# A change to a kernel

A Trainium2 kernel in Tile for eight cores. Each change is traced through the code before it is run; then its result is given, and at the end why.

## The inputs

From the reference program:

~~~python
kernel_name = 'mk_adj_ffn_d1_adj_r2_c0cf47'
_drawn_inputs = setup_float32
def setup_float32(seed: int=0):
    np.random.seed(seed)
    _w = jnp.asarray
    def _rec_inputs():
        import jax
        import jax.numpy as jnp
        _gk = jax.random.key(0)
        x = 7.22e-05 + 1 * jax.random.normal(jax.random.fold_in(_gk, 1), (64, 128, 512), jnp.float32)
        _a = jax.random.bernoulli(jax.random.fold_in(_gk, 2), 0.125, (64, 128, 128))
        _a = jnp.logical_or(_a, jnp.swapaxes(_a, -1, -2))
        _a = jnp.logical_or(_a, jnp.eye(128, dtype=bool))
        _af = _a.astype(jnp.float32)
        _af = _af * jax.random.uniform(jax.random.fold_in(_gk, 3), (64, 128, 128), jnp.float32, 0.05, 4.42607)
        adj = _af
        return (x, adj)
    x, adj = _rec_inputs()
    def _L0_gnn_setup():
        import jax, jax.numpy as jnp
        import numpy as np
        NUM_HEADS = 16
        key = jax.random.key(0)
        ks = jax.random.split(key, 7)
        B, N, D = (16, 256, 512)
        return {'x': jax.random.normal(ks[0], (B, N, D), dtype=jnp.float32), 'spatial_encoding': jax.random.normal(ks[1], (B, N, N), dtype=jnp.float32), 'edge_encoding': jax.random.normal(ks[2], (B, N, N), dtype=jnp.float32), 'Wq': jax.random.normal(ks[3], (D, D), dtype=jnp.float32) * D ** (-0.5), 'Wk': jax.random.normal(ks[4], (D, D), dtype=jnp.float32) * D ** (-0.5), 'Wv': jax.random.normal(ks[5], (D, D), dtype=jnp.float32) * D ** (-0.5), 'Wo': jax.random.normal(ks[6], (D, D), dtype=jnp.float32) * D ** (-0.5)}
    _L0_gnn_all = _L0_gnn_setup()
    _L0_gnn_in = {k: v for k, v in _L0_gnn_all.items() if k in ('Wq', 'Wk', 'Wv', 'Wo')}
    del _L0_gnn_all
    def _L0_ffn_setup():
        import jax, jax.numpy as jnp
        import numpy as np
        B, S, D, E, K = (4, 1024, 512, 8, 2)
        EPS, W_THRES, TEMP = (0.0001, 0.1, 1.0)
        key = jax.random.key(0)
        k1, k2, k3, k4, k5 = jax.random.split(key, 5)
        x = jax.random.normal(k1, (B, S, D), dtype=jnp.float32)
        gate_W = jax.random.normal(k2, (D, E), dtype=jnp.float32) * 0.02
        gate_b = jnp.zeros((E,), dtype=jnp.float32)
        expert_W = jax.random.normal(k3, (E, D, D), dtype=jnp.float32) * 0.02
        expert_b = jnp.zeros((E, D), dtype=jnp.float32)
        return {'x': x, 'gate_W': gate_W, 'gate_b': gate_b, 'expert_W': expert_W, 'expert_b': expert_b}
    _L0_ffn_all = _L0_ffn_setup()
    _L0_ffn_in = {k: v for k, v in _L0_ffn_all.items() if k in ('gate_W', 'gate_b', 'expert_W', 'expert_b')}
    del _L0_ffn_all
    return {'x': x, 'adj': adj, 'L0_gnn_Wq': _L0_gnn_in['Wq'], 'L0_gnn_Wk': _L0_gnn_in['Wk'], 'L0_gnn_Wv': _L0_gnn_in['Wv'], 'L0_gnn_Wo': _L0_gnn_in['Wo'], 'L0_ffn_gate_W': _L0_ffn_in['gate_W'], 'L0_ffn_gate_b': _L0_ffn_in['gate_b'], 'L0_ffn_expert_W': _L0_ffn_in['expert_W'], 'L0_ffn_expert_b': _L0_ffn_in['expert_b']}
def setup_float32(seed=0):
    import zlib
    import numpy as np
    out = dict(_drawn_inputs(seed))
    spreads = {'L0_ffn_gate_b': (0.0, 0.1), 'L0_ffn_expert_b': (0.0, 0.1)}
    factors = {}
    for name, (base, spread) in spreads.items():
        noise = np.random.default_rng([zlib.crc32(name.encode()), seed]).standard_normal(out[name].shape)
        drawn = base * np.exp(spread * noise) if base else spread * noise
        out[name] = jnp.asarray(drawn.astype(out[name].dtype))
    for name, factor in factors.items():
        out[name] = (out[name] * factor).astype(out[name].dtype)
    return out
def setup_inputs():
    return {k: jnp.asarray(v).astype(jnp.bfloat16) for k, v in setup_float32(0).items()}
~~~

## The kernel

This version passes the check below.

~~~python
from contextlib import nullcontext
import numpy as np
import ml_dtypes
from concourse import mybir
import concourse.bass as bass
from concourse.libnrt import (
    PhysicalAddress,
    get_dma_mask_from_physical,
    logical_to_physical_core_id,
)
BF = mybir.dt.bfloat16
F32 = mybir.dt.float32
U32 = mybir.dt.uint32
ALU = mybir.AluOpType
ACT = mybir.ActivationFunctionType
AX = mybir.AxisListType
ENG = mybir.EngineType
NB = 8
I32 = mybir.dt.int32
G0, GN = 1, 4
CAP = 4
FIT = 2
EPS = 1e-4
WTH = 0.1
def input_shard_spec():
    m = ("core_a", "core_b", "hbm")
    return {"x": (m, None, None), "adj": (m, None, None)}
def kernel(tc, ins, outs):
    nc = tc.nc
    out = outs[0]
    x, adj = ins["x"], ins["adj"]
    pid_sp = nc.sync.partition_id()
    is0 = pid_sp == 0
    bf = ml_dtypes.bfloat16
    ident_np = np.eye(128, dtype=np.float32).astype(bf)
    sel_np = np.zeros((128, 4, 128), np.float32)
    for i in range(4):
        for g in range(4):
            sel_np[32 * i + g, g, :] = 1.0
    blk_np = np.zeros((128, 32), np.float32)
    for p in range(128):
        blk_np[p, p % 32] = 2.0
    const_d = nc.inline_tensor(np.concatenate([ident_np, blk_np.astype(bf)], axis=1))
    sel_d = nc.inline_tensor(sel_np.reshape(128, 512).astype(bf))
    selc_np = np.zeros((128, 4, 128), np.float32)
    for i in range(2):
        for q in range(4):
            selc_np[36 * i + q, q, :] = 1.0
    selc_d = nc.inline_tensor(selc_np.reshape(128, 512).astype(bf))
    tri_d = nc.inline_tensor(np.concatenate(
        [np.triu(np.ones((128, 128), np.float32), 1), np.ones((128, 128), np.float32)],
        axis=1).astype(bf))
    cf_d = nc.inline_tensor(
        np.tile((128.0 * CAP * np.arange(8)).astype(np.float32), (128, 1)))
    xd = nc.dram_tensor("xd", [8 * CAP * 128, 512], BF)
    yd = nc.dram_tensor("yd", [8 * CAP * 128, 512], BF)
    with (
        tc.tile_pool(name="cst", bufs=1) as cst,
        tc.tile_pool(name="sb", bufs=2) as sb,
        tc.tile_pool(name="small", bufs=2) as sm,
        tc.tile_pool(name="psS", bufs=1, space=bass.MemoryType.PSUM) as psS,
        tc.tile_pool(name="psB", bufs=1, space=bass.MemoryType.PSUM) as psB,
    ):
        const = cst.tile([128, 160], BF, name="const")
        sel_t = cst.tile([128, 512], BF, name="sel")
        xs = [cst.tile([128, 2, 512], BF, name=f"xs{p}") for p in range(4)]
        adjs = cst.tile([128, NB, 128], BF, name="adjs")
        adjR = [cst.tile([128, 4, 4, 128], BF, name=f"adjR{h}") for h in range(2)]
        adjT = [None] * NB
        adjTa = cst.tile([128, 4, 3, 128], BF, name="adjTa")
        adjTb = cst.tile([128, 4, 4, 128], BF, name="adjTb")
        adT = nc.dram_tensor("adT", [128, 896], BF)
        wraw = [cst.tile([128, 4, 512], BF, name=f"wraw{i}") for i in range(4)]
        wT = [cst.tile([128, 4, 512], BF, name=f"wT{i}") for i in range(4)]
        ew = cst.tile([128, 4, 8 * 512], BF, name="ew")
        warm = cst.tile([128, 512], BF, name="warm")
        tri = cst.tile([128, 256], BF, name="tri")
        reg0 = cst.tile([128, 8], F32, name="reg0")
        cum = [cst.tile([128, 8], BF, name=f"cum{i}") for i in range(GN)]
        w2s = cst.tile([128, GN, 2], F32, name="w2s")
        pos = cst.tile([128, GN, 2], U32, name="pos")
        flag = cst.tile([128, 1], I32, name="flag")
        xb = [cst.tile([128, 512], F32, name=f"xb{i}") for i in range(GN)]
        recv = nc.dram_tensor("recv", [NB + 1, 7, 128, 512], BF)
        ebp = cst.tile([128, 512], BF, name="ebp")
        selc_t = cst.tile([128, 512], BF, name="selc")
        cbp = [cst.tile([128, 4, 32], BF, name=f"cbp{i}") for i in range(2)]
        gw = cst.tile([128, 4, 8], BF, name="gw")
        gb = cst.tile([128, 8], BF, name="gb")
        xnT = [cst.tile([128, 4, 256], BF, name=f"xnT{p}") for p in range(4)]
        QT = [cst.tile([128, 4, 256], BF, name=f"QT{p}") for p in range(4)]
        KT = [cst.tile([128, 4, 256], BF, name=f"KT{p}") for p in range(4)]
        V = [cst.tile([128, 16, 33], BF, name=f"V{b}") for b in range(NB)]
        negm = [cst.tile([128, 4, 32], BF, name=f"negm{i}") for i in range(2)]
        iota8 = cst.tile([128, 8], F32, name="iota8")
        nhalf = cst.tile([128, 2], F32, name="nhalf")
        order = ["B0", "B1", "B2", "B3"]
        held = set()
        def bank(shape=(128, 512), dt=F32, hold=False):
            t = next(q for q in order if q not in held)
            order.remove(t)
            order.append(t)
            if hold:
                held.add(t)
            return psB.tile(list(shape), dt, name=t.lower(), tag=t), t
        def release(t):
            held.discard(t)
            order.remove(t)
            order.append(t)
        ident = const[:, 0:128]
        blk = const[:, 128:160].unsqueeze(1).to_broadcast([128, 4, 32])
        sel = sel_t[:].rearrange("p (g m) -> p g m", g=4)
        selc = selc_t[:].rearrange("p (q m) -> p q m", q=4)
        W = [ins["L0_gnn_Wq"], ins["L0_gnn_Wk"], ins["L0_gnn_Wv"], ins["L0_gnn_Wo"]]
        xr = x.rearrange("(p b) n d -> p n b d", b=2)
        def wload(eng, i):
            eng.dma_start(wraw[i][:], W[i].rearrange("(c p) d -> p c d", p=128))
        nc.vector.memset(warm[:], 0.0)
        nc.gpsimd.memset(nhalf[:], -0.5)
        nc.gpsimd.memset(ebp[64:96, :], 0.0)
        wq = W[0].rearrange("(c p) d -> p c d", p=128)
        nc.sync.dma_start(xs[0][:, 0, :], xr[0][:, 0, :])
        nc.scalar.dma_start(xs[0][:, 1, :], xr[0][:, 1, :])
        nc.sync.dma_start(const[:], const_d[:, :])
        nc.sync.dma_start(wraw[0][:, 2:4, :], wq[:, 2:4, :])
        nc.scalar.dma_start(wraw[0][:, 0:2, :], wq[:, 0:2, :])
        for c in (0, 2):
            nc.sync.dma_start(wraw[1][:, c:c + 2, :],
                              W[1].rearrange("(c p) d -> p c d", p=128)[:, c:c + 2, :])
        nc.sync.dma_start(xs[1][:], xr[1])
        nc.sync.dma_start(adjs[:], adj.rearrange("b n m -> n b m"))
        wload(nc.sync, 2)
        def adj_rows(batches):
            for b in batches:
                for i in range(4):
                    nc.sync.dma_start(
                        adjR[b // 4][32 * i:32 * i + 32, :, b % 4, :],
                        adj[b].rearrange("(j r) m -> r j m", j=4))
        def late_loads():
            adj_rows(range(1, 4))
            nc.sync.dma_start(gw[:], ins["L0_ffn_gate_W"].rearrange("(c p) e -> p c e", p=128))
            nc.sync.dma_start(gb[:], ins["L0_ffn_gate_b"].rearrange("(o e) -> o e", o=1).to_broadcast([128, 8]))
            nc.sync.dma_start(selc_t[:], selc_d[:, :])
            nc.sync.dma_start(ebp[64:72, :], ins["L0_ffn_expert_b"][:, :])
            nc.sync.dma_start(xs[3][:], xr[3])
            nc.sync.dma_start(tri[:], tri_d[:, :])
            nc.sync.dma_start(reg0[:], cf_d[:, :])
            for e in range(8):
                nc.sync.dma_start(
                    ew[:, :, e * 512:(e + 1) * 512],
                    ins["L0_ffn_expert_W"][e].rearrange("(c p) f -> p c f", p=128),
                )
            for h in range(2):
                nc.sync.dma_start(
                    xd.rearrange("(h a p) d -> h p a d", h=2, p=128)[h],
                    warm[:].unsqueeze(1).to_broadcast([128, 4 * CAP, 512]))
            adj_rows(range(4, NB))
        nc.sync.dma_start(sel_t[:], sel_d[:, :])
        adj_rows([0])
        wload(nc.sync, 3)
        nc.sync.dma_start(xs[2][:], xr[2])
        for t in negm:
            nc.vector.memset(t[:], 0.0)
        for t in cbp:
            nc.gpsimd.memset(t[:], 0.0)
        for b in range(NB):
            nc.gpsimd.memset(V[b][:, :, 32:33], 1.0)
        nc.gpsimd.iota(iota8[:], pattern=[[1, 8]], base=0, channel_multiplier=0,
                       allow_small_or_imprecise_dtypes=True)
        with tc.collective(
            replica_groups=[list(range(8))], shared_outs=[recv[:, :, :, :]], sems=NB + 1
        ) as cc:
            def ln_stats(srcs, tag):
                n = len(srcs)
                mv = sm.tile([128, n, 2], F32, name="mv", tag="mv" + tag)
                rs = sm.tile([128, n], F32, name="rs", tag="rs" + tag)
                for q, src in enumerate(srcs):
                    st = sm.tile([128, 6], F32, name="bnst", tag="bnst" + tag)
                    nc.vector.bn_stats(st[:], src)
                    nc.vector.bn_aggr(mv[:, q, :], st[:])
                nc.gpsimd.tensor_scalar(rs[:], mv[:, :, 1], 1e-5, None, op0=ALU.add)
                nc.gpsimd.tensor_tensor(rs[:], rs[:], nhalf[:, 0:n], op=ALU.pow)
                return mv, rs
            def ln_apply(dst, src, mv, rs, q):
                nc.vector.tensor_scalar(
                    dst, src, mv[:, q, 0:1], rs[:, q:q + 1],
                    op0=ALU.subtract, op1=ALU.mult,
                )
            def transpose4(dst, src, dve=False):
                ps = bank([128, 4, 128], BF)[0]
                for k in range(4):
                    nc.tensor.transpose(ps[:, k, :], src[:, k * 128:(k + 1) * 128], ident)
                if dve:
                    nc.vector.tensor_copy(dst, ps)
                else:
                    nc.scalar.copy(dst, ps)
            def wtrans(i, hf, tag, dve):
                ps = mm_tile(tag, [128, 4, 256], BF)
                for c in range(2):
                    for kd in range(4):
                        nc.tensor.transpose(
                            ps[:, kd, c * 128:(c + 1) * 128],
                            wraw[i][:, 2 * hf + c, kd * 128:(kd + 1) * 128], ident,
                        )
                d = wT[i][:, :, hf * 256:(hf + 1) * 256]
                if dve:
                    nc.vector.tensor_copy(d, ps[:])
                else:
                    nc.scalar.copy(d, ps[:])
            def x_t(p, q, xn, tag=None, dve=None):
                ps = mm_tile(tag, [128, 4, 128], BF)
                for k in range(4):
                    nc.tensor.transpose(ps[:, k, :], xn[:, k * 128:(k + 1) * 128], ident)
                evac(xnT[p][:, :, q * 128:(q + 1) * 128], ps[:], dve)
            def ln1_stats(p):
                return ln_stats([xs[p][:, q, :] for q in range(2)], "a")
            def ln1_apply(p, l):
                tr = []
                for q in range(2):
                    xn = sb.tile([128, 512], BF, name="xn", tag="xn", bufs=4)
                    ln_apply(xn[:], xs[p][:, q, :], *l, q)
                    tr.append(lambda q=q, xn=xn: x_t(p, q, xn))
                return tr
            early = [0]
            def mm_tile(tag=None, shape=(128, 512), dt=F32):
                if tag is None:
                    return bank(shape, dt)[0]
                return psS.tile(list(shape), dt, name="mms", tag=tag)
            def evac(d, ps, dve=None, scale=1.0):
                if dve is None:
                    dve = early[0]
                if dve:
                    nc.vector.tensor_scalar(d, ps, scale, None, op0=ALU.mult)
                else:
                    nc.scalar.activation(d, ps, ACT.Copy, scale=scale)
            def proj_qk(p, i, oo, tag=None, dve=None):
                ps = mm_tile(tag)
                for q in range(2):
                    o = 2 * oo + q
                    for k in range(4):
                        nc.tensor.matmul(
                            ps[:, q * 256:(q + 1) * 256],
                            wT[i][:, k, o * 128:(o + 1) * 128],
                            xnT[p][:, k, :], start=(k == 0), stop=(k == 3),
                        )
                d = (QT, KT)[i][p][:, 2 * oo:2 * oo + 2, :]
                pr = ps[:].rearrange("p (q t) -> p q t", q=2)
                evac(d, pr, dve, 512.0 ** -0.5 if i == 0 else 1.0)
            def proj_v(b, tag=None, dve=None):
                ps = mm_tile(tag)
                p, q = divmod(b, 2)
                for k in range(4):
                    nc.tensor.matmul(
                        ps[:], xnT[p][:, k, q * 128:(q + 1) * 128], wT[2][:, k, :],
                        start=(k == 0), stop=(k == 3),
                    )
                evac(V[b][:, :, 0:32], ps[:].rearrange("p (h d) -> p h d", h=16), dve)
            def proj(p):
                r = []
                for i in range(2):
                    for oo in range(2):
                        r.append(lambda i=i, oo=oo: proj_qk(p, i, oo))
                for q in range(2):
                    r.append(lambda q=q: proj_v(2 * p + q))
                return r
            def adj_t(b, tag=None, dve=None):
                ps = mm_tile(tag)
                for j in range(4):
                    for i in range(4):
                        nc.tensor.matmul(
                            ps[32 * i:32 * i + 32, j * 128:(j + 1) * 128],
                            adjs[:, b, 32 * j:32 * j + 32], ident,
                            start=True, stop=True, tile_position=(0, 32 * i),
                            skip_group_check=True,
                        )
                adjT[b] = sb.tile([128, 4, 128], BF, name="adjT", tag="adjT", bufs=1)
                evac(adjT[b][:].rearrange("p j n -> p (j n)"), ps[:], dve)
            def adj_ts():
                ps = mm_tile(None, [128, 7, 128], BF)
                for k in range(7):
                    nc.tensor.transpose(ps[:, k, :], adjs[:, 1 + k, :], ident)
                aT = cst.tile([128, 7, 128], BF, name="aT")
                nc.scalar.copy(aT[:], ps[:])
                nc.sync.dma_start(adT[:, :], aT[:].rearrange("p b n -> p (b n)"))
                for t, b0, nb in ((adjTa, 1, 3), (adjTb, 4, 4)):
                    for i in range(4):
                        nc.sync.dma_start(
                            t[32 * i:32 * i + 32].rearrange("r j b n -> r j (b n)"),
                            adT[:, (b0 - 1) * 128:(b0 + nb - 1) * 128]
                            .rearrange("(j r) x -> r j x", j=4))
                    for k in range(nb):
                        adjT[b0 + k] = t[:, :, k, :]
            def score_mm(T, b, bias, lh, rh, nmT=None):
                p, q = divmod(b, 2)
                ts = slice(q * 128, (q + 1) * 128)
                for j in range(4):
                    for i in range(4):
                        r = slice(32 * i, 32 * i + 32)
                        nc.tensor.matmul(
                            T[i][:, :, 32 * j:32 * j + 32], bias[r, j, :], blk[r],
                            start=(j == 0), stop=True, tile_position=(32 * i, 0),
                            skip_group_check=(j > 0),
                        )
                for g in range(4):
                    for i in range(4):
                        r = slice(32 * i, 32 * i + 32)
                        nc.tensor.matmul(
                            T[i][:, g, :], lh[p][r, g, ts], rh[p][r, g, ts],
                            start=False, stop=True, tile_position=(32 * i, 0),
                            skip_group_check=True,
                        )
                if nmT is not None:
                    for g in range(4):
                        for i in range(4):
                            r = slice(32 * i, 32 * i + 32)
                            nc.tensor.matmul(
                                T[i][:, g, :], sel[r, g, :], nmT[r, :],
                                start=False, stop=True, tile_position=(32 * i, 0),
                                skip_group_check=True,
                            )
            def score_tiles(name):
                return [psS.tile([128, 4, 128], F32, name=f"{name}{i}", tag=f"S{i}")
                        for i in range(4)]
            def scores(b):
                S = score_tiles("S")
                score_mm(S, b, adjT[b], QT, KT)
                for i in range(4):
                    nc.vector.tensor_reduce(
                        negm[b % 2][:, i, 0:4], S[i][:], axis=AX.X, op=ALU.max, negate=True
                    )
            def max_t(b, dve=False):
                ps = bank([128, 128], BF)[0][:]
                nc.tensor.transpose(
                    ps, negm[b % 2][:].rearrange("p a c -> p (a c)"), ident)
                nmT = sb.tile([128, 128], BF, name="nmT", tag="nmT")
                if dve:
                    nc.vector.tensor_copy(nmT[:], ps)
                else:
                    nc.scalar.copy(nmT[:], ps)
                return nmT
            def scores_t(b, nmT):
                ST = score_tiles("ST")
                score_mm(ST, b, adjR[b // 4][:, :, b % 4, :], KT, QT, nmT)
                PT = []
                for i in range(4):
                    t = sb.tile([128, 4, 128], BF, name="PT", tag=f"PT{i}")
                    nc.scalar.activation(t[:], ST[i][:], ACT.Exp)
                    PT.append(t)
                return PT
            def pv(b, PT, hf, oN):
                nm = negm[b % 2]
                o = bank([128, 2, 4, 33])[0]
                for ii in range(2):
                    for g in range(4):
                        h = 4 * g + 2 * hf + ii
                        nc.tensor.matmul(
                            o[:, ii, g, :], PT[2 * hf + ii][:, g, :], V[b][:, h, :],
                            start=True, stop=True,
                        )
                with tc.high_priority(offset=400):
                    rr = sm.tile([128, 2, 4], F32, name="rr", tag="rr")
                    mk = sm.tile([128, 2, 4], F32, name="mk", tag="mk")
                    nc.vector.reciprocal(rr[:], o[:, :, :, 32])
                    nc.vector.scalar_tensor_tensor(
                        mk[:], o[:, :, :, 32], 128.0, nm[:, 2 * hf:2 * hf + 2, 0:4],
                        op0=ALU.not_equal, op1=ALU.logical_or,
                    )
                    nc.vector.tensor_tensor(rr[:], rr[:], mk[:], op=ALU.mult)
                    nc.vector.tensor_tensor(
                        oN[:, :, 2 * hf:2 * hf + 2, :].rearrange("p g i d -> p i g d"),
                        o[:, :, :, 0:32],
                        rr[:].unsqueeze(3).to_broadcast([128, 2, 4, 32]), op=ALU.mult,
                    )
            def out_proj(b, oT):
                ps = mm_tile()
                for k in range(4):
                    nc.tensor.matmul(ps[:], oT[:, k, :], wT[3][:, k, :],
                                     start=(k == 0), stop=(k == 3))
                with tc.high_priority(offset=400):
                    x2 = sb.tile([128, 512], BF, name="x2", tag="x2", bufs=4)
                    nc.vector.tensor_tensor(x2[:], ps[:], xs[b // 2][:, b % 2, :], op=ALU.add)
                    mv, rs = ln_stats([x2[:]], "b")
                    x2n = sb.tile([128, 512], BF, name="x2n", tag="x2n")
                    ln_apply(x2n[:], x2[:], mv, rs, 0)
                return x2, x2n
            def gate_mm(x2T):
                gp = mm_tile(None, [128, 8])[:]
                for k in range(4):
                    nc.tensor.matmul(gp, x2T[:, k, :], gw[:, k, :],
                                     start=(k == 0), stop=(k == 3))
                return gp
            def gate(b, gp):
                s = sm.tile([128, 8], F32, name="s", tag="s")
                nc.vector.tensor_tensor(s[:], gp, gb[:], op=ALU.add)
                nc.vector.tensor_scalar(s[:], s[:], EPS, None, op0=ALU.max)
                t8 = sm.tile([128, 8], F32, name="t8", tag="t8")
                i8 = sm.tile([128, 8], U32, name="i8", tag="i8")
                nc.vector.max(t8[:], s[:])
                d8 = sm.tile([128, 8], F32, name="d8", tag="d8")
                nc.vector.tensor_scalar(d8[:], t8[:], t8[:, 0:1], None, op0=ALU.subtract)
                e8 = sm.tile([128, 8], F32, name="e8", tag="e8")
                es = sm.tile([128, 1], F32, name="es", tag="es")
                nc.scalar.activation(e8[:], d8[:], ACT.Exp, accum_out=es[:])
                nc.vector.max_index(i8[:], t8[:], s[:])
                oh = sm.tile([128, 2, 8], F32, name="oh", tag="oh")
                nc.vector.tensor_tensor(
                    oh[:], iota8[:].unsqueeze(1).to_broadcast([128, 2, 8]),
                    i8[:, 0:2].unsqueeze(2).to_broadcast([128, 2, 8]), op=ALU.is_equal)
                ri = sm.tile([128, 1], F32, name="ri", tag="ri")
                nc.vector.reciprocal(ri[:], es[:])
                w2 = sm.tile([128, 2], F32, name="w2", tag="w2")
                wt = sm.tile([128, 1], F32, name="wt", tag="wt")
                nc.vector.tensor_scalar(w2[:], e8[:, 0:2], ri[:], WTH, op0=ALU.mult, op1=ALU.max)
                nc.vector.scalar_tensor_tensor(
                    wt[:], w2[:, 0:1], w2[:, 1:2], w2[:, 0:1], op0=ALU.add, op1=ALU.bypass)
                rt = sm.tile([128, 1], F32, name="rt", tag="rt")
                nc.vector.reciprocal(rt[:], wt[:])
                nc.vector.tensor_scalar(w2[:], w2[:], rt[:], 0.5, op0=ALU.mult, op1=ALU.mult)
                c1 = sm.tile([128, 8], F32, name="c1", tag="c1")
                nc.vector.tensor_scalar(c1[:], oh[:, 0, :], w2[:, 0:1], None, op0=ALU.mult)
                cb = cbp[b % 2]
                nc.vector.scalar_tensor_tensor(
                    cb[:, 0:3, 0:8], oh[:, 1:2, :].to_broadcast([128, 3, 8]), w2[:, 1:2],
                    c1[:].unsqueeze(1).to_broadcast([128, 3, 8]), op0=ALU.mult, op1=ALU.add)
                return cb, oh, w2
            scat = []
            def route(b, cb, oh, w2, x2n, x2, cT):
                i = b - G0
                ohs = sm.tile([128, 8], BF, name="ohs", tag="ohs")
                nc.vector.tensor_tensor(ohs[:], oh[:, 0, :], oh[:, 1, :], op=ALU.add)
                nc.gpsimd.tensor_copy(w2s[:, i], w2[:])
                pp = mm_tile(None, [128, 8])[:]
                nc.tensor.matmul(pp, tri[:, 0:128], ohs[:], start=True, stop=(i == 0))
                if i > 0:
                    nc.tensor.matmul(pp, tri[:, 128:256], cum[i - 1][:], start=False, stop=True)
                    nc.vector.tensor_tensor(cum[i][:], cum[i - 1][:], ohs[:], op=ALU.add)
                else:
                    nc.vector.tensor_copy(cum[i][:], ohs[:])
                pf = sm.tile([128, 8], F32, name="pf", tag="pf")
                nc.vector.tensor_tensor(pf[:], pp, reg0[:], op=ALU.add)
                pm = sm.tile([128, 2, 8], F32, name="pm", tag="pm")
                nc.vector.tensor_tensor(
                    pm[:], oh[:], pf[:].unsqueeze(1).to_broadcast([128, 2, 8]), op=ALU.mult)
                pk = sm.tile([128, 2], F32, name="pk", tag="pk")
                nc.vector.tensor_reduce(pk[:], pm[:], axis=AX.X, op=ALU.add)
                nc.vector.tensor_copy(pos[:, i, :], pk[:])
                for j in range(2):
                    d = nc.gpsimd.indirect_dma_start(
                        out=xd[:, :],
                        out_offset=bass.IndirectOffsetOnAxis(ap=pos[:, i, j:j + 1], axis=0),
                        in_=x2n[:], in_offset=None,
                    )
                    for q in scat:
                        tc.declare_no_dep(d.ins, q.ins, reason="distinct rows")
                    scat.append(d)
                ps = bank()[0]
                nc.tensor.matmul(ps[:], cT[64:96, :], ebp[64:96, :],
                                 start=True, stop=True, tile_position=(64, 0))
                nc.vector.tensor_tensor(xb[i][:], ps[:], x2[:], op=ALU.add)
            def spill_flag():
                tot = mm_tile(None, [128, 8])[:]
                nc.tensor.matmul(tot, tri[:, 128:256], cum[GN - 1][:], start=True, stop=True)
                mx = sm.tile([128, 1], F32, name="mx", tag="mx")
                nc.vector.tensor_reduce(mx[:], tot, axis=AX.X, op=ALU.max)
                nc.vector.tensor_scalar(flag[:], mx[:], 128.0 * FIT, None, op0=ALU.is_gt)
            xdr = xd.rearrange("(e c p) d -> p e c d", c=CAP, p=128)
            ydr = yd.rearrange("(e c p) d -> p e c d", c=CAP, p=128)
            def tile_load(e, c, tag="xg", bufs=6):
                g = sb.tile([128, 512], BF, name="xg", tag=tag, bufs=bufs)
                d = nc.sync.dma_start(g[:], xdr[:, e, c, :])
                for q in scat:
                    tc.add_manual_dep(
                        d.ins, q.ins.name,
                        mybir.DependencyInfo(mybir.DependencyClass.Sync,
                                             mybir.DependencyReason.DATA),
                        reason="rows placed")
                return g
            def tile_tr(g):
                t = sb.tile([128, 4, 128], BF, name="xgT", tag="xgT", bufs=3)
                transpose4(t[:], g)
                return t
            def tile_mm(e, c, gT):
                ps = bank()[0]
                for k in range(4):
                    nc.tensor.matmul(ps[:], gT[:, k, :], ew[:, k, e * 512:(e + 1) * 512],
                                     start=(k == 0), stop=(k == 3))
                y = sb.tile([128, 512], BF, name="y", tag="y", bufs=4)
                nc.scalar.copy(y[:], ps[:])
                nc.sync.dma_start(ydr[:, e, c, :], y[:])
            def spill():
                r = nc.values_load(flag[0:1, 0:1], min_val=0, max_val=1,
                                   engines=[ENG.PE, ENG.Activation, ENG.SP])
                t0, t1 = [t for t in order if t not in held][:2]
                with tc.If(r > 0):
                    for e in range(8):
                        for c in range(FIT, CAP):
                            g = tile_load(e, c, "xn", 4)
                            pt = psB.tile([128, 4, 128], BF, name="pt", tag=t0)
                            for k in range(4):
                                nc.tensor.transpose(
                                    pt[:, k, :], g[:, k * 128:(k + 1) * 128], ident)
                            gT = sb.tile([128, 4, 128], BF, name="gT", tag="adjT", bufs=1)
                            nc.scalar.copy(gT[:], pt[:])
                            ps = psB.tile([128, 512], F32, name="py", tag=t1)
                            for k in range(4):
                                nc.tensor.matmul(
                                    ps[:], gT[:, k, :], ew[:, k, e * 512:(e + 1) * 512],
                                    start=(k == 0), stop=(k == 3))
                            y = sb.tile([128, 512], BF, name="ys", tag="xn", bufs=4)
                            nc.scalar.copy(y[:], ps[:])
                            nc.sync.dma_start(ydr[:, e, c, :], y[:])
            def tile_pieces():
                T = [(e, c) for e in range(8) for c in range(FIT)]
                g, gT = {}, {}
                def piece(n):
                    if n == 0:
                        for m in range(4):
                            g[m] = tile_load(*T[m])
                        gT[0] = tile_tr(g[0])
                    if n + 4 < len(T):
                        g[n + 4] = tile_load(*T[n + 4])
                    if n + 1 < len(T):
                        gT[n + 1] = tile_tr(g[n + 1])
                    tile_mm(*T[n], gT[n])
                r = [lambda n=n: piece(n) for n in range(len(T))]
                r.insert(8, spill)
                return r
            def collect(b):
                i = b - G0
                g = []
                for j in range(2):
                    t = sb.tile([128, 512], BF, name="yg", tag=f"yg{j}", bufs=2)
                    nc.gpsimd.indirect_dma_start(
                        out=t[:], out_offset=None, in_=yd[:, :],
                        in_offset=bass.IndirectOffsetOnAxis(ap=pos[:, i, j:j + 1], axis=0),
                    )
                    g.append(t)
                xf = sb.tile([128, 512], F32, name="xf", tag="xf", bufs=1)
                nc.vector.scalar_tensor_tensor(
                    xf[:], g[0][:], w2s[:, i, 0:1], xb[i][:], op0=ALU.mult, op1=ALU.add)
                ot = sb.tile([128, 512], BF, name="ot", tag="ot", bufs=4)
                nc.vector.scalar_tensor_tensor(
                    ot[:], g[1][:], w2s[:, i, 1:2], xf[:], op0=ALU.mult, op1=ALU.add)
                nc.sync.dma_start(out[b], ot[:])
                send(b, ot)
            def comb_t(cb):
                ct = bank([128, 128], BF)[0][:]
                nc.tensor.transpose(ct, cb[:].rearrange("p i e -> p (i e)"), ident)
                cT = sb.tile([128, 128], BF, name="cT", tag="cT")
                nc.scalar.copy(cT[:], ct)
                return cT
            def comb_scale(b, cT, x2T):
                last = b == NB - 1
                sums = [bank(hold=True) for _ in range(2 if last else 1)]
                for h, (ps, _) in enumerate(sums):
                    c = slice(256 * h, 256 * h + 256) if last else slice(0, 512)
                    nc.tensor.matmul(ps[:, c], cT[64:96, :], ebp[64:96, c],
                                     start=True, stop=False, tile_position=(64, 0))
                pb = [mm_tile(f"S{h}" if last or b < 2 else None) for h in range(2)]
                for q in range(4):
                    for h in range(2):
                        r = slice(32 * h, 32 * h + 32)
                        nc.tensor.matmul(
                            pb[h][:, q * 128:(q + 1) * 128], selc[r, q, :], cT[r, :],
                            start=True, stop=True, tile_position=(32 * h, 0),
                            skip_group_check=True)
                xe = []
                for h in range(2):
                    cB = sb.tile([128, 4, 128], BF, name="cB", tag="cB")
                    nc.scalar.copy(cB[:].rearrange("p e n -> p (e n)"), pb[h][:])
                    for q in range(2):
                        t = sb.tile([128, 2, 4, 128], BF, name="xe", tag=f"xe{h}{q}")
                        nc.vector.tensor_tensor(
                            t[:], x2T[:].unsqueeze(1).to_broadcast([128, 2, 4, 128]),
                            cB[:, 2 * q:2 * q + 2].unsqueeze(2).to_broadcast([128, 2, 4, 128]),
                            op=ALU.mult)
                        xe.append(t)
                return sums, xe
            def ffn(b, x2, sums, xe):
                def piece(e, c0, c1):
                    cols = slice(c0, c1)
                    ps, held_bank = sums[1 if c0 else 0]
                    for k in range(4):
                        nc.tensor.matmul(
                            ps[:, cols], xe[e // 2][:, e % 2, k, :],
                            ew[:, k, e * 512 + c0:e * 512 + c1],
                            start=False, stop=(e == 7 and k == 3))
                    if e == 7:
                        ot = sb.tile([128, 512], BF, name="ot", tag="ot", bufs=4)
                        with tc.high_priority(offset=400):
                            nc.vector.tensor_tensor(
                                ot[:, cols], ps[:, cols], x2[:, cols], op=ALU.add)
                        nc.sync.dma_start(out[b][:, cols], ot[:, cols])
                        release(held_bank)
                        send(b, ot, c0, c1)
                if b < NB - 1:
                    return [lambda e=e: piece(e, 0, 512) for e in range(8)]
                r = [lambda e=e: piece(e, 0, 256) for e in range(8)]
                r += [lambda e=e: piece(e, 256, 512) for e in range(8)]
                return r
            def slot(b, c0):
                return b + (1 if c0 else 0)
            def rank0_store(b, c0, c1):
                nc.sync.dma_start(
                    out.rearrange("(r b) n d -> b r n d", r=8)[b, 1:8, :, c0:c1],
                    recv[slot(b, c0)][:, :, c0:c1], cond=is0, cond_hint=True,
                )
            pend = []
            def send(b, ot, c0=0, c1=512):
                take = pend.pop(0) if pend else None
                for arm in tc.SwitchCoreId([ENG.Pool], n=256):
                    r = arm.logical % 8
                    base = arm.logical - r
                    node = arm.node_id_4 & 1
                    dst = logical_to_physical_core_id(base, node, trn_type="TRN2")
                    if r == 0:
                        if take is not None:
                            if not st.get("met"):
                                cc.wait_entry_barrier(synchronizes=[recv[:, :, :, :]])
                            tot = 0
                            for q in range(1, 8):
                                src = logical_to_physical_core_id(
                                    base + q, node, trn_type="TRN2")
                                tot += bin(get_dma_mask_from_physical(src, dst)).count("1")
                            cc.wait_inc(cc.sems[slot(take[0], take[1])], tot,
                                        acquire=[recv[slot(take[0], take[1])]])
                    elif ot is not None:
                        me = arm.pa.phys
                        pa = PhysicalAddress.from_phys(dst)
                        cc.remote_dma(
                            recv[slot(b, c0), r - 1][:, c0:c1], ot[:, c0:c1],
                            remote_sem=cc.sems[slot(b, c0)],
                            pid=pa.pnc, routing_id=pa.rid,
                            dma_engine_mask=get_dma_mask_from_physical(me, dst),
                        )
                if take is not None:
                    st["met"] = True
                    rank0_store(*take[:3])
                if ot is not None:
                    pend.append((b, c0, c1, st["n"]))
            st = {"n": 0}
            fill = []
            pre = []
            lag = [3]
            def F(n):
                for _ in range(n):
                    if len(fill) > lag[0]:
                        fill.pop(0)()
                        st["n"] += 0.5 if lag[0] == 0 else 1
                        if pend and st["n"] >= pend[0][3] + 3:
                            send(NB, None)
            def need(b):
                while pre and pre[0][0] <= b:
                    pre.pop(0)[1]()
            def add_pre(p, tr):
                pr = proj(p)
                if p == 1:
                    wo = [(lambda h=h: wtrans(3, h, None, h == 0)) for h in range(2)]
                    e = tr + wo + pr
                elif p == 2:
                    pre[-1:-1] = [(2 * p - 2, tr[1])]
                    pre[-3:-3] = [(2 * p - 2, tr[0])]
                    e = pr
                else:
                    pre[-1:-1] = [(2 * p - 2, t) for t in tr]
                    e = pr
                pre.extend((2 * p, f) for f in e)
            prev = None
            def gate_stage(prev, x2T):
                gp = gate_mm(x2T)
                return gate(prev[0], gp)
            def comb_part(prev, x2T, cT, g):
                b = prev[0]
                if G0 <= b < G0 + GN:
                    route(b, *g, prev[2], prev[1], cT)
                    if b == G0 + GN - 1:
                        spill_flag()
                        fill.extend(tile_pieces())
                        fill.extend((lambda q=q: collect(q)) for q in range(G0, G0 + GN))
                    return
                sums, xe = comb_scale(prev[0], cT, x2T)
                fill.extend(ffn(prev[0], prev[1], sums, xe))
            def Q(n):
                for _ in range(n):
                    if pre:
                        pre.pop(0)[1]()
            with tc.manual_schedule(engines={ENG.PE}):
                wps = mm_tile("S3")
                for k in range(8):
                    nc.tensor.matmul(wps[:], warm[:, 0:128], warm[:], start=True, stop=True)
                with tc.manual_schedule(engines={ENG.DVE, ENG.Activation, ENG.Pool, ENG.SP}):
                    xn0 = []
                    lst = [ln_stats([xs[0][:, q, :]], "a") for q in range(2)]
                    for q in range(2):
                        xn = sb.tile([128, 512], BF, name="xn", tag="xn", bufs=4)
                        ln_apply(xn[:], xs[0][:, q, :], *lst[q], 0)
                        xn0.append(xn)
                    wtrans(0, 0, "S0", False)
                    x_t(0, 0, xn0[0], "S1", True)
                    wtrans(0, 1, "S2", False)
                    x_t(0, 1, xn0[1], "S3", True)
                    wtrans(1, 0, None, False)
                    proj_qk(0, 0, 0, "S1", dve=False)
                    wtrans(1, 1, None, True)
                    proj_qk(0, 0, 1, "S3", dve=True)
                    adj_t(0, None, True)
                    proj_qk(0, 1, 0, "S0", dve=False)
                    wtrans(2, 0, None, False)
                    l1 = ln_stats([xs[1][:, q, :] for q in range(2)], "a")
                    proj_qk(0, 1, 1, None, dve=True)
                    wtrans(2, 1, None, False)
                    scores(0)
                    tr1 = []
                    for q in range(2):
                        xn = sb.tile([128, 512], BF, name="xn", tag="xn", bufs=4)
                        ln_apply(xn[:], xs[1][:, q, :], *l1, q)
                        tr1.append(lambda q=q, xn=xn: x_t(1, q, xn))
                    adj_ts()
                    proj_v(0, None, False)
                    proj_v(1, None, False)
                    nmT = max_t(0, True)
                late_loads()
                add_pre(1, tr1)
                q0 = {0: (0, 4, 1, 1, 1, 1, 0, 0, 4), 1: (1, 2, 1, 1, 2, 1, 1, 0, 1),
                      2: (1, 0, 0, 0, 0, 0, 1, 0, 0), 3: (0, 0, 0, 1, 0, 0, 0, 0, 0)}
                for b in range(NB):
                    with (tc.manual_schedule(engines={ENG.DVE}) if b < 1 else nullcontext()):
                        qs = q0.get(b, (0,) * 9)
                        PT = scores_t(b, nmT)
                        early[0] = 1
                        Q(qs[0])
                        F(1)
                        if prev is not None:
                            x2T = sb.tile([128, 4, 128], BF, name="x2T", tag="x2T")
                            transpose4(x2T[:], prev[2], True)
                        F(1)
                        Q(qs[1])
                        early[0] = 0
                        if prev is not None:
                            g = gate_stage(prev, x2T)
                        Q(qs[2])
                        if b < 2:
                            l = ln1_stats(2 + b)
                        oN = sb.tile([128, 4, 4, 32], BF, name="oN", tag="oN")
                        pv(b, PT, 0, oN)
                        F(1)
                        Q(qs[3])
                        pv(b, PT, 1, oN)
                        if b < 2:
                            add_pre(2 + b, ln1_apply(2 + b, l))
                        if b + 1 < NB:
                            need(b + 1)
                            scores(b + 1)
                        F(1)
                        Q(qs[4])
                        oT = sb.tile([128, 4, 128], BF, name="oT", tag="oT")
                        transpose4(oT[:], oN[:].rearrange("p g i d -> p (g i d)"))
                        F(1)
                        Q(qs[5])
                        x2, x2n = out_proj(b, oT)
                        if prev is not None:
                            cT = comb_t(g[0])
                        F(1)
                        Q(qs[6])
                        if prev is not None:
                            comb_part(prev, x2T, cT, g)
                        F(1 if b > 1 else 0)
                        Q(qs[7])
                        if b + 1 < NB:
                            nmT = max_t(b + 1)
                        F(1 if b > 1 else 0)
                        Q(qs[8])
                    prev = (b, x2, x2n)
                x2T = sb.tile([128, 4, 128], BF, name="x2T", tag="x2T")
                lag[0] = 0
                F(2)
                transpose4(x2T[:], prev[2], True)
                F(1)
                g = gate_stage(prev, x2T)
                F(3)
                cT = comb_t(g[0])
                F(1)
                comb_part(prev, x2T, cT, g)
                F(len(fill))
            send(NB, None)
~~~

## The check

Each version is built for the chip and then run in the instruction-level simulator with its race detector on. The run must end, and the outputs must be finite and agree with the reference within bounds. A version can fail by a data race, a semaphore race, a deadlock, NaN or inf, wrong values, a read of memory that it has not written, or a refusal by the build. The simulator fills memory that was never written with NaN and refuses most reads of bytes that still belong to an earlier tile. Tile gives a tile its slot at its first write; tiles of one tag take their slots in the order in which the code first writes them, while other ready work may be reordered; a deadlock over slots is found when the kernel is built.

## Change 1, to the kernel above

~~~diff
--- before.py
+++ after.py
@@ -17,7 +17,7 @@
 ENG = mybir.EngineType
 NB = 8
 I32 = mybir.dt.int32
-G0, GN = 1, 4
+G0, GN = 0, 4
 CAP = 4
 FIT = 2
 EPS = 1e-4
@@ -477,7 +477,7 @@
                 return g
             def tile_tr(g):
                 t = sb.tile([128, 4, 128], BF, name="xgT", tag="xgT", bufs=3)
-                transpose4(t[:], g)
+                transpose4(t[:], g, True)
                 return t
             def tile_mm(e, c, gT):
                 ps = bank()[0]
@@ -523,7 +523,7 @@
                         gT[n + 1] = tile_tr(g[n + 1])
                     tile_mm(*T[n], gT[n])
                 r = [lambda n=n: piece(n) for n in range(len(T))]
-                r.insert(8, spill)
+                r.append(spill)
                 return r
             def collect(b):
                 i = b - G0
@@ -643,7 +643,7 @@
             pre = []
             lag = [3]
             def F(n):
-                for _ in range(n):
+                for _ in range(n * (2 if len(fill) > 14 else 1)):
                     if len(fill) > lag[0]:
                         fill.pop(0)()
                         st["n"] += 0.5 if lag[0] == 0 else 1
@@ -721,8 +721,9 @@
                     nmT = max_t(0, True)
                 late_loads()
                 add_pre(1, tr1)
-                q0 = {0: (0, 4, 1, 1, 1, 1, 0, 0, 4), 1: (1, 2, 1, 1, 2, 1, 1, 0, 1),
-                      2: (1, 0, 0, 0, 0, 0, 1, 0, 0), 3: (0, 0, 0, 1, 0, 0, 0, 0, 0)}
+                q0 = {0: (0, 4, 1, 1, 1, 1, 0, 0, 2), 1: (1, 0, 1, 0, 1, 1, 1, 0, 1),
+                      2: (1, 0, 1, 0, 1, 0, 1, 0, 1), 3: (0, 0, 1, 0, 1, 0, 1, 0, 1),
+                      4: (0, 0, 1, 0, 1, 0, 1, 0, 1)}
                 for b in range(NB):
                     with (tc.manual_schedule(engines={ENG.DVE}) if b < 1 else nullcontext()):
                         qs = q0.get(b, (0,) * 9)
~~~

### Trace

1. Hunks in order.
 - `G0, GN = 0, 4`: routed batches become 0 to 3. It touches `xd`, `pos`, `w2s`, `xb`, `cum` (index `b - G0`). Dense batches become 4 to 7, which touch held banks B0 to B3 and tags `xe*`, `cB`, `x2`, `ot`.
 - `transpose4(t[:], g, True)`: the `xgT` evacuation moves from ScalarE to VectorE.
 - `r.append(spill)`: the `tc.If` moves from index 8 to 16 of `r`. It uses two B tags, `xn`, `adjT`, `yd`.
 - `F`: two pops per call while `len(fill) > 14`.
 - `q0`: later draining of `pre`; row 4 is new. It touches `xnT`, `QT`, `KT`, `V`, tag `xn`.

2. Routed indices. `i = b - G0` is 0..3, matching `xb`, `cum`, `pos`, `w2s`, each of GN = 4. Four batches hold 512 tokens, each choosing two different experts, so one expert gets at most 512 rows. `reg0` gives 128·4·e and the regions are CAP·128 = 512 rows, so the last legal index 4095 is not passed. Route(0) takes the `i == 0` branch, with `stop=(i == 0)` and a plain copy into `cum[0]`. `spill_flag` fires at b = 3, inside loop b = 4. The indices close.

3. Is everything route(0) reads available at loop b = 1? `tri`, `reg0`, `gw`, `ebp` and the zero fill of `xd` are written in `late_loads`, which the code runs before the loop. The scatter into `xd[:, :]` overlaps the zero-fill writes and comes later in code, so tracked dependencies order it. `tile_load` adds a Sync edge to every entry of `scat`, and all eight entries exist when piece 0 is popped.

4. The new evacuation. The call becomes `nc.vector.tensor_copy(dst, ps)`, PSUM bf16 into SBUF bf16. The Trainium skill's PSUM page allows VectorE to read PSUM at any dtype at an element-aligned address; the restricted direction is narrow writes to PSUM, and this writes SBUF. The PE transpose writes runs of 128 bf16 elements with unit step, so each pair is one aligned word. The bank dependency between PE and VectorE comes from the tile. This closes.

5. `pre` by hand. Start: x_t(1,0), x_t(1,1), two `wtrans(3)`, four qk(1), v2, v3: ten entries keyed 2.
 - b=0: Q(4) takes both x_t and both wtrans; two single pops take qk 00 and 01. Four remain when `add_pre(2)` runs. The insertions give qk10, qk11, x_t(2,0), v2, x_t(2,1), v3, then six keyed 4. The next two single pops take qk10 and qk11. `out_proj(0)` reads `wT[3]`, already transposed. Q(2) takes x_t(2,0), v2.
 - b=1: Q(1) takes x_t(2,1), then v3. `add_pre(3)` places both x_t(3,·) before v5. `need(2)` finds key 4 first and pops nothing; `scores(2)` reads QT[1] and KT[1], finished at b=0. Four more pops take qk(2).
 - b=2: v4, x_t(3,0), x_t(3,1), v5, qk300.
 - b=3: qk301, qk310, qk311, v6. `scores(4)` reads pair 2, done at b=1.
 - b=4: v7; `pre` is empty.

6. Are V tiles ready? pv(2) and pv(3) read V[2] (popped b=0) and V[3] (popped b=1). pv(4) and pv(5) read V[4], V[5], popped at b=2. pv(6) and pv(7) read V[6], V[7], popped at b=3 and b=4. `scores(6)` at b=5 reads pair 3, done at b=3. Each producer precedes its reader in code.

7. Tag `xn` has four slots. Pair 2 takes the slots of `xn0`, read long before. Pair 3 is written at b=1 and needs the slots of pair 1, whose x_t ran in the Q(4) of b=0. Spill's `xn` tiles come after x_t(3,·) at b=2. No reader lies behind a later writer.

8. `fill` and held banks. Could one more late dense batch exhaust four banks?
 - b=4: 16 pieces + spill + 4 collects = 21. The two F calls pop two each (21→19→17): pieces 0 to 3.
 - b=5: F: 17→15, 15→13, then 12, 11, 10, 9. Pieces 4 to 11 are gone. comb_scale(4) holds one bank and adds 8: 17. F: 15, 13. All 16 pieces are gone.
 - b=6: spill, collects 0 to 3, ffn4 e0; seven left. comb_scale(5) makes two held and 15 entries. F pops two, e1 and e2, then one, e3: 12.
 - b=7: e4, e5, e6, e7 (release), ffn5 e0, e1: six left. comb_scale(6) makes held {5, 6} and 14 entries; 14 > 14 is false. F pops e2, then e3: 12.
 - Tail, lag 0: F(2) e4, e5; F(1) e6; F(3) e7 (release), ffn6 e0, e1; F(1) e2. comb_scale(7) adds two: three held.
 At most three are held, so `next(...)` always finds a bank.

9. Does comb_scale get two distinct banks for `pb`, whose matmuls interleave? For b=4 one is held, for 5 and 6 two are held including its own, leaving at least two, and `bank` rotates `order`. For b=7 the tags are S0 and S1, whose score tiles were consumed at b=7. The two row tiles therefore write different banks, as the PSUM collision rule needs.

10. Slots of the dense batches. `xe*` has two slots: xe(6), at b=7 after F6, needs xe(4), whose last reader e7 popped at F4. xe(7) needs xe(5), whose e7 popped in the tail's F(3), before comb_part(7). `x2` has four: x2(4) to x2(7) take separate slots, and x2(0) to x2(3) end in route by b=4. `x2n` has two, and x2n(b) is scattered in loop b+1 before x2n(b+2) is written. No slot cycle.

11. Spill at b=6: `order` minus one held bank leaves three, so `t0, t1` exist, and neither is the bank accumulating ffn4. `adjT` was last read in scores(0). It writes `yd` rows of c = 2, 3, the pieces c = 0, 1. Collects still follow it in `fill`, and their gather reads `yd[:, :]`, which overlaps every earlier write, so tracking orders them. Rows gathered at rank below 256 come from pieces; a higher rank implies the flag is 1. No unwritten row is picked.

12. Sends. Order is 0, 1, 2, 3, 4, 5, 6, 7a, 7b. Slots are 0..7 and 8, each semaphore used once. `pend` never exceeds one: each `send` pops before it pushes. The last push, 7b, is popped by the closing `send(NB, None)`. The first `take` still meets `not st.get("met")`. Rank 0's waits are on sends that do not wait for rank 0's later work.

13. The end: `F(len(fill))` sees 21 entries, so it loops 42 times, but `len(fill) > lag[0]` with lag 0 stops at empty. Everything is drained, all eight outputs are written.

14. Weighing. The riskiest place is bank exhaustion and `xe` reuse from the later dense batch; it closes by the doubled F, since `release(held_bank)` for batch 4 is reached at F4 of b=7, before comb_scale(6). Arithmetic for batch 0 becomes what batch 1 already used. No fault was found; the forecast is a pass, with residual risk in the scheduler around the moved `tc.If`.

Verdict before the run: it passes the check (chance of passing: 87 in 100).

### Result

The version passed the check.

## Why change 1 passed

A near version deadlocked:

~~~text
concourse.bass_interp.DeadlockException: Deadlock detected!
Tile b3_4103 (needed by I-4105, InstMatmult from kernel.py::563) is waiting for a slot of tag 'B3' of pool 'psB' (bufs=1); all of that tag's slots are held by b3_4102.
If the tiles on a line above must be live at the same time, raise bufs= for their tag or give some of them another tag.
Core 0, ins I-4106, InstMatmult from kernel.py::563 deadlocked waiting for instruction I-4105, InstMatmult from kernel.py::563 to start in instruction I-4106
Core 0, ins I-4107, InstMatmult from kernel.py::563 deadlocked waiting for instruction I-4105, InstMatmult from kernel.py::563 to start in instruction I-4107
[cut]
~~~

From that version to this one:

~~~diff
--- before.py
+++ after.py
@@ -644,5 +644,5 @@
             lag = [3]
             def F(n):
-                for _ in range(n):
+                for _ in range(n * (2 if len(fill) > 14 else 1)):
                     if len(fill) > lag[0]:
                         fill.pop(0)()
~~~

The tightest place is `pb = [mm_tile(f"S{h}" if last or b < 2 else None) for h in range(2)]` for batch 6. Both tiles come from `bank()`, and their matmuls interleave `for q` and `for h`, so two unheld B tags are needed. The rule comes from the code and the settled facts: each B tag has one slot (`bufs=1`), and PE follows code order under `manual_schedule`.

With single pops, the 21 entries at b=4 shrink too slowly. After each batch's eight pieces are added, `fill` stands at 21 again at b=5, 6 and 7. At b=7 the six pops end at ffn(4) e2, so batches 4, 5 and 6 are all held. One bank is left and both `pb` tiles take it. The second tile's first matmul waits for the first tile, whose remaining matmuls follow it on PE. The message fits: `b3_4103` waits for tag 'B3', held by `b3_4102`. Line 563, counted from the hunk headers of the diffs, is the `nc.tensor.matmul(` that writes `pb[h]` in `comb_scale`, so the message names a `pb` pair, and only batch 6's pair finds a single free bank.

With `n * (2 if len(fill) > 14 else 1)`, `release(held_bank)` for batch 4 comes at the fourth F of b=7, before `comb_scale(6)`. Two banks are held and two are free. Batch 7 uses `S0` and `S1`. In the original kernel, dense batch 0 also took the S tags.

On a chip. No chip run of this version is shown, and a pass in the simulator leaves that open.

The trace in hindsight. Steps 8 and 9 decided it: the pop counts put batch 4's e7 at the fourth F of b=7, and step 9 asked whether `pb` gets two distinct banks. Recounted, the sequence 21, 17, 9, 17, 13, 7, 15, 12, 6, 14, 12 holds, as do three held at most and 42 final trips. Step 8's "At most three are held" does not by itself protect `pb`, which needs two free banks; step 9 supplies that. Step 9 argued from the PSUM collision rule, while the near version failed on a single slot. The pass settles the doubt over the scheduler around the moved `tc.If` for this build and run only.

To carry over. When work is queued behind code that holds rotating one-slot PSUM tags, count pops per trip to each release and confirm that enough unheld tags remain for tiles whose matmuls interleave, not merely that one remains.
